# A change to a kernel

A Trainium2 kernel in raw Bass. Each change is traced through the code before it is run; then its result is given, and at the end why.

## The inputs

From the reference program:

~~~python
kernel_name = 'mk_gps_d2_gnn_r32_f13a30'
~~~

The reference program's inputs, by name, type and shape:

~~~text
x: float32 [3125, 256]
src: int32 [50000]
dst: int32 [50000]
edge_weight: float32 [50000]
L0_gnn_weight: float32 [256, 256]
L0_mix_W_qk: float32 [2, 256, 256]
L0_mix_b_qk: float32 [2, 256]
L0_mix_W_v: float32 [256, 256]
L0_mix_b_v: float32 [256]
L0_mix_gamma: float32 [256]
L0_mix_beta: float32 [256]
L0_ffn_router_w: float32 [32, 256]
L0_ffn_router_b: float32 [32]
L0_ffn_W1: float32 [32, 256, 64]
L0_ffn_b1: float32 [32, 64]
L0_ffn_W2: float32 [32, 64, 256]
L0_ffn_b2: float32 [32, 256]
L1_gnn_W_in: float32 [256, 256]
L1_gnn_b_in: float32 [256]
L1_gnn_W_agg: float32 [3, 256, 256]
L1_gnn_W_self: float32 [3, 256, 256]
L1_gnn_b_hid: float32 [3, 256]
L1_gnn_W_out: float32 [256, 256]
L1_gnn_b_out: float32 [256]
L1_mix_W_qkv: float32 [256, 768]
L1_mix_b_qkv: float32 [768]
L1_mix_W_out: float32 [256, 256]
L1_mix_b_out: float32 [256]
L1_ffn_Wr: float32 [256, 8]
L1_ffn_br: float32 [8]
L1_ffn_W1: float32 [8, 256, 512]
L1_ffn_b1: float32 [8, 512]
L1_ffn_W2: float32 [8, 512, 256]
L1_ffn_b2: float32 [8, 256]
L1_ffn_gamma: float32 [256]
L1_ffn_beta: float32 [256]
~~~

## The kernel

This version passes the check below. Parts that the changes do not touch are left out, as marked.

~~~python
from contextlib import ExitStack
import concourse.bass as bass
from concourse import mybir
F32 = mybir.dt.float32
BF16 = mybir.dt.bfloat16
F32R = mybir.dt.float32r
F16 = mybir.dt.float16
I32 = mybir.dt.int32
U32 = mybir.dt.uint32
ALU = mybir.AluOpType
ACT = mybir.ActivationFunctionType
AX = mybir.AxisListType.X
P = 128
N, D, E = 3125, 256, 50000
KD = D // P
T = -(-N // P)
TAIL = N - (T - 1) * P
NP = T * P
EC = -(-E // P)
EREST = E - (EC - 1) * P
UB = 8
UN = -(-EC // UB)
# ... lines 23 to 29 stand in the diff
RING = 8
AW = D + 1
EX, H0 = 32, 64
FT = -(-((N + EX * (P - 1)) // P) // 8) * 8
# ... lines 34 to 38 left out
LN_ASK = (1, 3, 4)
ROWTOT, POSITIONS, TABLE, EXPERT_PARTS, HEAVY_TOTAL, HEAVY_IDS, HEAVY_ROWS, HEAVY_REST, HEAVY_SEL, CHOSEN = range(1, 11)
# ... lines 41 to 46 stand in the diff
CH = [(c * 512, min(512, N - c * 512)) for c in range(-(-N // 512))]
def gps_kernel(nc, x, src, dst, edge_weight, gnn0_W, mix0_Wqk, mix0_bqk, mix0_Wv, mix0_bv, mix0_gamma,
# ... lines 49 to 51 left out
    adj = nc.dram_tensor("adj", [TRASH + SPARE, 2], F32).ap()
    adj_c = nc.dram_tensor("adj_c", [TRASH, 1], F16).ap()
    xT_d = nc.dram_tensor("xT_d", [NP, D], F32).ap()
    xs_d = nc.dram_tensor("xs_d", [FT * P, D], F32).ap()
    ys_d = nc.dram_tensor("ys_d", [FT * P, D], F32).ap()
    with ExitStack() as ctx:
# ... lines 58 to 60 left out
        def sem(name):
            if name not in sems:
                sems[name] = ctx.enter_context(nc.semaphore(name))
            return sems[name]
        misc = sb("misc", [P, 1280])
        edgeF = sb("edgeF", [P, 3 * UB * UN])
        x_sb = sb("x_sb", [P, T, D])
        rows = sb("rows", [P, T, D])
# ... lines 69 to 72 left out
        accF = sb("accF", [P, 6564])
# ... lines 74 to 78 left out
        gF = sb("gF", [P, 2048])
# ... lines 80 to 88 left out
        rowid = sb("rowid", [P, 1])
# ... lines 90 to 95 left out
        banks = [ctx.enter_context(nc.psum_tensor(f"bank{i}", [P, 512], F32)) for i in range(4)]
# ... lines 97 to 114 left out
        Kc = edgeF[:, 0:UB * UN]
        sums = edgeF[:, UB * UN:3 * UB * UN].rearrange("p (u c) -> p u c", c=2)
        valsP = edgeF[:, UB * UN:3 * UB * UN].bitcast(BF16).rearrange("p (u c) -> p u c", c=4)
        z = edgeF[:, 0:2 * D].rearrange("p (s n) -> p s n", s=2)
        hb = edgeF[:, 2 * D:4 * D].rearrange("p (s k n) -> p s k n", s=2, k=KD)
        pairs = [b.rearrange("p (n c) -> p n c", c=2)
                 for b in (hT[:, :, :].rearrange("p k n -> p (k n)"), vals[:, :, :].rearrange("p t d -> p (t d)"))]
        cpack = accF[:, 0:NP].bitcast(F16).rearrange("p (s n) -> p s n", s=2)
        into_parts = accF[:, 5888:5888 + T * T].rearrange("p (k t) -> p k t", t=T)
# ... lines 124 to 131 stand in the diff
        level, wT, res1, res2 = eR[:, EW * 13:EW * 14], *(eR[:, EW * i:EW * (i + 1)] for i in range(7, 10))
        seen = xT[:, :, :].rearrange("p k n -> p (k n)").bitcast(BF16).rearrange("p (k n) -> p k n", n=256)
        below = wB[:, 1992:1992 + 2 * (T - 1)]
        most, most_i, second = cnt[0:2 * (T - 1), 0:1], cntI[0:2 * (T - 1), 0:1], off[0:2 * (T - 1), 0:1]
        landed = eidx[0:1, 16:16 + 2 * (T - 1)].rearrange("p (c k) -> p c k", k=T - 1)
        need = endt[0:1, 0:T - 1]
        cross = gF[:, :].bitcast(BF16).rearrange("p (s b n) -> p s b n", s=2, b=2)
# ... lines 139 to 143 left out
        def same_at(n, b, a, end):
            first = sum((UB - j) * P // 2 for j in range(b))
            if n % 2 == 0:
                home = accF[:, NP + first:NP + first + (UB - b) * P // 2]
            elif b < 5:
                home = wB[:, first:first + (UB - b) * P // 2]
            else:
# ... lines 151 to 158 stand in the diff
        WqT = wA[:, 2048:2560].rearrange("p (k n) -> p k n", k=KD)
        bn = wA[:, 2560:3072].rearrange("p (k n) -> p k n", k=KD)
# ... lines 161 to 163 left out
        f_x = accF[:, 0:1024].rearrange("p (s n) -> p s n", s=4)
# ... lines 165 to 218 left out
        def pt(ap):
            return ap.rearrange("(t p) d -> p t d", p=P)
        def kp(ap):
            return ap.rearrange("(k p) n -> p k n", p=P)
        def row(ap):
            return ap.rearrange("(a n) -> a n", a=1)
# ... lines 225 to 231 stand in the diff
            return m * (t - a) // (b - a)
        def turned_count(j):
            return 16 * ((T + XR - 1 - j % XR) // XR + j // XR + 1)
        def after_product(engine, l, d):
            if d % CB == CB - 1:
                engine.wait_ge(sem("chunk_done"), (CC - 1) * (l * T - 1) + d // CB + 1)
            else:
                engine.wait_ge(sem("walked"), 10 * (l - 1) + d // 2 + 1 - (d > 9) - (d > 19))
        @block.sync
        def _(sp):
# ... lines 242 to 262 stand in the diff
            sp.dma_start(Wk, kp(mix0_Wqk[1])).then_inc(w, 16)
            sp.dma_start(Wq, kp(mix0_Wqk[0])).then_inc(w, 16)
            sp.dma_start(colb[:, 0:2], mix0_bqk[1].rearrange("(k p) -> p k", p=P), allow_slow_non_contiguous=True).then_inc(w, 16)
            sp.dma_start(colb[:, 2:4], mix0_bqk[0].rearrange("(k p) -> p k", p=P), allow_slow_non_contiguous=True).then_inc(w, 16)
            sp.dma_start(colb[:, 4:6], mix0_gamma.rearrange("(k p) -> p k", p=P), allow_slow_non_contiguous=True).then_inc(w, 16)
            sp.dma_start(colb[:, 6:8], mix0_beta.rearrange("(k p) -> p k", p=P), allow_slow_non_contiguous=True).then_inc(w, 16)
# ... lines 269 to 278 stand in the diff
                    first, others = (sp.value_load(landed[0:1, i, k:k + 1], min_val=16, max_val=16 * ((EC + 2 - i) // 3)) for i in range(2))
                else:
                    first, others = (16 * ((EC + 2 - i) // 3) for i in range(2))
# ... lines 282 to 284 left out
            def load_pairs(k):
                if k >= 2:
# ... lines 287 to 294 stand in the diff
                s = k % T
                sp.dma_start(counts[:, k % 2, :], adj_c[s * PANEL:(s + 1) * PANEL, :].rearrange("(p n) a -> p (n a)", p=P))\
                    .then_inc(sem(f"panel{k % 2}"), 16)
            sp.wait_ge(sem("zeros_stored"), 16 * ZP)
            sp.wait_ge(sem("et_done"), T)
            sp.wait_ge(sem("lam_done"), T)
            sp.wait_ge(sem("written_by"), 1)
# ... lines 302 to 322 left out
            sp.dma_start(rowb[0:1, 768:1024], row(gnn1_bout)).then_inc(w, 16)
            sp.dma_start(rowb[0:1, 1024:1280], row(mix1_bout)).then_inc(w, 16)
            sp.dma_start(first_bias, gnn1_bhid[0].rearrange("(k p) -> p k", p=P), allow_slow_non_contiguous=True).then_inc(w, 16)
            sp.dma_start(hid_bias[:, 2:6], gnn1_bhid[1:3].rearrange("l (k p) -> p (l k)", p=P), allow_slow_non_contiguous=True).then_inc(w, 16)
            sp.dma_start(qk_bias[:, 0, :], row(mix1_bqkv[D:2 * D]).to_broadcast([P, D])).then_inc(w, 16)
            sp.dma_start(qk_bias[:, 1, :], row(mix1_bqkv[0:D]).to_broadcast([P, D])).then_inc(w, 16)
# ... lines 329 to 339 left out
            for s in range(4):
                sp.wait_ge(sem(f"f_stored{s}"), 16 * FT // 4)
# ... lines 342 to 368 left out
            sp.dma_start(rowb[0:1, 512:520], row(ffn1_br)).then_inc(sem("wr_loaded"), 16)
# ... lines 370 to 382 left out
            sp.dma_start(bcast[:, :], row(ffn1_gamma).to_broadcast([P, D])).then_inc(w, 16)
            sp.dma_start(wB[:, 0:D], row(ffn1_beta).to_broadcast([P, D])).then_inc(w, 16)
            for c in range(9):
                sp.wait_ge(sem("out_ready"), c + 1)
                a, n = 3 * c, 3 if c < 8 else 0
                if n:
                    sp.dma_start(pt(out[a * P:(a + n) * P, :]), result[:, a:a + n, :]).then_inc(sem("out_stored"), 16)
                else:
                    sp.dma_start(out[a * P:N, :], result[0:TAIL, a, :]).then_inc(sem("out_stored"), 16)
            sp.wait_ge(sem("out_stored"), 16 * 9)
        @block.gpsimd
        def _(pool):
            c = sem("consts")
# ... lines 396 to 407 left out
            nc.gpsimd.tensor_scalar(rowok[:, :], rowid[:, :], float(TAIL), None, ALU.is_lt).then_inc(c, 1)
            for a, b in PARTS:
                nc.gpsimd.iota(place[:, a:b], pattern=[[1, b - a]], base=0, channel_multiplier=0).then_inc(sem("places"), 1)
            pool.wait_ge(sem("places"), 2)
            pool.wait_ge(sem("cleared"), 16 * (T + 1))
# ... lines 413 to 419 left out
            pool.wait_ge(sem("lin_taken"), 3 * T)
            nc.gpsimd.memset(f_w1[:, :, :, H0:P], 1.0).then_inc(sem("consts"), 1)
            pool.wait_ge(sem("consts"), 8)
            nc.gpsimd.memset(f_w2[H0:P, :, :], 0.0).then_inc(sem("consts"), 1)
            pool.wait_ge(sem("consts"), 9)
            nc.gpsimd.memset(f_h[H0:P, :, :], 1.0).then_inc(sem("consts"), 1)
            pool.wait_ge(sem("consts"), 10)
            pool.wait_ge(sem("zeros_stored"), 16 * ZP)
            pool.wait_ge(sem("routed"), POSITIONS)
            for t in range(T):
                pool.indirect_dma_start(xs_d, bass.IndirectOffsetOnAxis(ap=posI[0:tw(t), t:t + 1], axis=0),
                                        rows[0:tw(t), t, :], None).then_inc(sem("tokens_scattered"), 16)
# ... lines 432 to 443 left out
            for s in range(4):
                pool.wait_ge(sem(f"f_stored{s}"), 16 * FT // 4)
# ... lines 446 to 451 left out
            for g in range(3 * T):
                k = T + g
                pool.wait_ge(sem(f"panel{k % 2}"), panel_count(k))
                for c in range(CC):
                    if g >= 1:
                        if c < CC - 1:
                            pool.wait_ge(sem("chunk_done"), (CC - 1) * (g - 1) + c + 1)
# ... lines 459 to 462 left out
                    pool.wait_ge(sem("chunks"), CC * g + c + 1)
        @block.scalar
        def _(act):
            step = [0]
            def link(ins):
                step[0] += 1
                ins.then_inc(sem("act_step"), 1)
                act.wait_ge(sem("act_step"), step[0])
# ... lines 471 to 478 left out
            def take_linearT(first, chunks, dest, bias):
                for e in range(KD):
                    for c, (a, n) in enumerate(chunks):
                        i = e * len(chunks) + c
                        act.wait_ge(sem("lt_done"), first + i + 1)
                        nc.scalar.activation(dest[:, e, a:a + n], banks[2 + i % 2][:, 0:n], ACT.Identity,
                                             bias=bias[:, e:e + 1]).then_inc(sem("lt_taken"), 1)
            def square_key(k):
                act.wait_ge(sem("m_key"), k + 1)
                nc.scalar.activation(s_k2[:, k % 2, :], s_k2[:, k % 2, :], ACT.Square, accum_out=m1[:, 2:3]).then_inc(sem("m_square"), 1)
# ... lines 489 to 508 left out
            def take_rows(g):
                act.wait_ge(sem("next_done"), g + 1)
                nc.scalar.copy(rows[:, g % T, :], banks[3][:, 0:D]).then_inc(sem("next_rows"), 1)
# ... lines 512 to 532 left out
            def beside_block(g):
# ... lines 534 to 564 left out
                    take_high(l + 1, range(6, 8))
                if g in (T, 2 * T):
# ... lines 567 to 573 stand in the diff
                    u = n * UB + UB - 2 + b
                    last = nc.scalar.activation(cross[:, i, b, :], key_banks[:, (n + 1) % 2, :], ACT.Square, bias=Kc[:, u:u + 1], scale=-1.0)
                link(last)
                for b in range(2):
                    last = nc.scalar.activation(cross[:, i, b, :], cross[:, i, b, :], ACT.Relu, bias=ones[:, 0:1], scale=-1.0,
                                                accum_out=later2[:, i, b:b + 1])
                last.then_inc(sem("cross_ready"), 1)
# ... lines 581 to 598 stand in the diff
                    act.wait_ge(sem("lam_done"), t - 1)
                nc.scalar.copy(xt[0:tw(t), t % 2].rearrange("p k n -> p (k n)"), banks[t % 2][0:tw(t), 0:D])\
# ... lines 601 to 603 left out
            for k in range(KD):
                act.wait_ge(sem("mix_made"), k + 1)
                nc.scalar.copy(WqT[:, k, :], banks[k][:, 0:D]).then_inc(sem("mix_kept"), 1)
            act.wait_ge(sem("mix_made"), 2 * KD + 1)
            for k in range(KD):
                nc.scalar.copy(Mx[:, k, :], banks[2 + k][:, 0:D]).then_inc(sem("mix_kept"), 1)
# ... lines 610 to 617 stand in the diff
                    act.wait_ge(sem(f"counts_stored{k % 2}"), 16 * (k // 2))
                for t in range(T):
                    last = nc.scalar.activation(cpack[:, k % 2, t * P:(t + 1) * P], pairs[k % 2][:, t * P:(t + 1) * P, 1], ACT.Copy,
                                                accum_out=into_parts[:, k, t:t + 1])
                last.then_inc(sem("counts_packed"), 1)
                act.wait_ge(sem("counts_packed"), k + 1)
                act.dma_start(adj_c[k * PANEL:(k + 1) * PANEL, :].rearrange("(p n) a -> p (n a)", p=P), cpack[:, k % 2, :])\
# ... lines 625 to 627 left out
            act.wait_ge(sem("lin_taken"), 3 * T)
# ... lines 629 to 732 left out
        def _(dve):
            step = [0]
            V = nc.vector
            def link(ins):
                step[0] += 1
                ins.then_inc(sem("dve_step"), 1)
                dve.wait_ge(sem("dve_step"), step[0])
            def layer_norm(k, source, dest, ready, after=None, have_stats=False):
# ... lines 741 to 751 left out
                for t in range(T + 4):
                    if t < T:
                        V.tensor_scalar(dest[:, t, :], source[:, t, :], mv[:, t, 0:1], ln[:, 2, t:t + 1],
                                        ALU.subtract, ALU.mult).then_inc(sem(ready), 1)
                    if after and t >= 4:
                        after(t - 4)
            def newton(r, v, tmp):
                link(V.tensor_tensor(tmp, r, r, ALU.mult))
                link(V.tensor_tensor(tmp, tmp, v, ALU.mult))
# ... lines 761 to 772 stand in the diff
            V.tensor_tensor(order[:, 0:P], tri[:, :], ident[:, :], ALU.add)
            for b in range(UB):
                V.tensor_scalar(spare[:, b:b + 1], rowid[:, :], float(TRASH + b * P), None, ALU.add)
            dve.wait_ge(sem("edges_loaded"), 96)
            dve.wait_ge(sem("places"), 2)
            V.tensor_scalar(place, place, 18, None, ALU.logical_shift_left)
            link(V.tensor_scalar(t1, srcE, 7, None, ALU.logical_shift_right))
            V.tensor_scalar(level, t1, -1.0, float(T + 1), ALU.mult, ALU.add)
            link(V.tensor_scalar(ordered, t1, -1.0, float(T + 1), ALU.mult, ALU.add))
# ... lines 782 to 786 left out
            link(V.scalar_tensor_tensor(t1, t2, float(T), t1, ALU.mult, ALU.add))
            link(V.scalar_tensor_tensor(t1, t1, float(P), srcE, ALU.mult, ALU.add))
            A, B, C = (u.bitcast(I32) for u in unsorted)
            V.tensor_scalar(A, t1, (1 << 18) - 1, None, ALU.bitwise_and)
            V.tensor_scalar(C, wE, (1 << 15) - 1, None, ALU.bitwise_and)
            V.tensor_scalar(t2, t1, 18, None, ALU.logical_shift_right)
            link(V.tensor_scalar(B, wE, 15, (1 << 17) - 1, ALU.logical_shift_right, ALU.bitwise_and))
            link(V.tensor_scalar(t2, t2, 17, None, ALU.logical_shift_left))
            V.tensor_tensor(A, A, ordered, ALU.bitwise_or)
# ... lines 796 to 838 stand in the diff
                    u = n * UB + b
                    last = V.scalar_tensor_tensor(same_at(n, b, b, UB), key_banks[:, n % 2, b * P:UB * P], Kc[:, u:u + 1],
                                                  order[:, 0:(UB - b) * P], ALU.is_equal, ALU.mult, accum_out=later[:, n % 2, b:b + 1])
                last.then_inc(sem("same_ready"), 1)
            def merge(n):
# ... lines 844 to 846 left out
                V.tensor_tensor(off_spare, Kc[:, c], spare, ALU.subtract)
# ... lines 848 to 857 left out
                if n < UN - 1:
                    link(V.tensor_tensor(left2, left1, carry[:, i, :, :, 0], ALU.subtract))
                    link(V.tensor_copy(carry[:, i, :, :, 1], left2))
                    V.tensor_tensor(carry[:, i, :, :, 2], left2, carry[:, i, :, :, 1], ALU.subtract)\
                        .then_inc(sem("carry_ready"), 1)
            def edge_units(first, end):
                for n in range(first, end + 1):
                    if n < end:
                        find_same(n)
# ... lines 867 to 890 stand in the diff
                link(V.tensor_scalar(cntI[:, 0:nb], cntI[:, 0:nb], 7, None, ALU.logical_shift_right))
                link(V.tensor_copy(cnt[:, 0:nb], cntI[:, 0:nb]))
                link(V.tensor_tensor_scan(endt[:, 0:nb], ones[:, 0:nb], cnt[:, 0:nb], 0.0, ALU.mult, ALU.add))
                link(V.tensor_tensor(off[:, 0:nb], endt[:, 0:nb], cnt[:, 0:nb], ALU.subtract))
                link(V.tensor_scalar(off[:, 0:nb], off[:, 0:nb], float(P), -1.0, ALU.mult, ALU.add))
                link(V.tensor_tensor(off[:, 0:nb], off[:, 0:nb], pre, ALU.add))
            dve.wait_ge(sem("x_loaded"), 32)
            layer_norm(0, x_sb, rows, "normed")
            dve.wait_ge(sem("w_block0"), 11 * 16)
            for t in range(T):
                b = banks[4 + t % 2]
# ... lines 902 to 914 stand in the diff
            for k in range(KD):
                last = V.tensor_scalar(bn[:, k, :], banks[4 + k][:, 0:D], kinv[:, k:k + 1], None, ALU.mult)
# ... lines 917 to 925 left out
            for k in range(KD):
                link(V.tensor_scalar(bn[:, k, :], bn[:, k, :], bnmv[:, 2 * k:2 * k + 1], bnt[:, 4 + k:5 + k],
# ... lines 928 to 939 stand in the diff
                dve.wait_ge(sem(f"panel{k % 2}"), panel_count(k))
                if k >= 2:
                    dve.wait_ge(sem("dense_done"), k - 1)
                V.tensor_copy(wpack[:, k % 2, :], pairs[k % 2][:, :, 0]).then_inc(sem("weights_packed"), 1)
            def sum_degrees(k):
                V.tensor_reduce(deg_parts[:, k, :], pairs[k % 2][:, :, 1].rearrange("p (t a) -> p a t", a=P), AX, ALU.add)\
# ... lines 946 to 957 left out
            def take_logits(t):
                dve.wait_ge(sem("lin_done"), 2 * T + t + 1)
                V.tensor_tensor(r_lg[:, t, :], banks[4 + t % 2][:, 0:EX], rbias, ALU.add).then_inc(sem("lin_taken"), 1)
            dve.wait_ge(sem("zeros_stored"), 16 * ZP)
# ... lines 962 to 964 left out
            dve.wait_ge(sem("lin_taken"), 3 * T)
# ... lines 966 to 975 left out
            V.tensor_reduce(rowtot[:, 0:EX], r_oh, AX, ALU.add).then_inc(sem("routed"), 1)
# ... lines 977 to 991 left out
            V.tensor_copy(eidx[32:33, 0:FT], f_exp[32:33, :]).then_inc(sem("routed"), 1)
# ... lines 993 to 1008 left out
            V.tensor_reduce(rowtot[:, 0:1], into, AX, ALU.add).then_inc(sem("routed"), 1)
# ... lines 1010 to 1018 left out
            V.tensor_reduce(endt[:, 0:HS], h_work.rearrange("p t m -> p m t"), AX, ALU.add).then_inc(sem("routed"), 1)
# ... lines 1020 to 1063 left out
            dve.wait_ge(sem("f_y_ready"), FT + 2)
            V.tensor_tensor(heavy_rest, heavy_in[:, :, :, 1], heavy_near, ALU.subtract).then_inc(sem("routed"), 1)
# ... lines 1066 to 1070 left out
            def rows_out(t):
                b = banks[4 + t % 2]
                dve.wait_ge(sem("lin_done"), 3 * T + t + 1)
                V.tensor_tensor(rows[:, t, :], b[:, 0:D], gbias, ALU.add).then_inc(sem("lin_taken"), 1)
# ... lines 1075 to 1078 left out
            def cut_high(t):
                dve.wait_ge(sem("lin_taken"), 3 * T + t + 1)
# ... lines 1081 to 1085 left out
            def take_low(t):
                dve.wait_ge(sem("high_cut"), t + 1)
                V.tensor_tensor(hparts[:, t, D:2 * D], rows[:, t, :], hi_first[:, t % 4], ALU.subtract).then_inc(sem("low_done"), 1)
            dve.wait_ge(sem("heavy_stored"), 16)
            def prepare(j, i):
                a, b = GROUPS[j]
                if i < b - a:
                    t = a + i
                    dve.wait_ge(sem(f"gathered{t % RING}"), 16 * (t // RING + 1))
                    V.bn_stats(stats[:, t, :], x_sb[:, t, :]).then_inc(sem("x_added"), 1)
# ... lines 1096 to 1104 left out
                else:
                    t = a + i - (b - a) - 1
                    V.tensor_scalar(rows[:, t, :], x_sb[:, t, :], mv[:, t, 0:1], ln[:, 2, t:t + 1],
                                    ALU.subtract, ALU.mult).then_inc(sem("normed"), 1)
# ... lines 1109 to 1119 left out
            V.tensor_tensor(heavy_sel[:, :, :], iota[:, 1:HS + 1].unsqueeze(1).to_broadcast([P, T, HS]),
                            rank.unsqueeze(2).to_broadcast([P, T, HS]), ALU.is_equal).then_inc(sem("routed"), 1)
            def cut_pair(l, j):
# ... lines 1123 to 1125 left out
                V.tensor_scalar(hi_next[:, j % 2].bitcast(I32), rows[:, 2 * j:2 * j + 2, :].rearrange("p t d -> p (t d)").bitcast(I32),
                                -4096, None, ALU.bitwise_and).then_inc(sem("high_cut"), 1)
            def low_pair(l, j):
                dve.wait_ge(sem("high_cut"), T + 13 * (l - 1) + j + 1)
                after_product(dve, l, 2 * j + 1)
                V.tensor_tensor(hparts[:, 2 * j:2 * j + 2, D:2 * D], rows[:, 2 * j:2 * j + 2, :],
                                hi_next[:, j % 2].rearrange("p (t n) -> p t n", n=D), ALU.subtract).then_inc(sem("low_done"), 2)
# ... lines 1133 to 1179 left out
            def add_values(k):
                dve.wait_ge(sem("m_out"), k + 1)
                dve.wait_ge(sem("m_rows"), k + 1)
                V.tensor_tensor(x_sb[:, k, :], x_sb[:, k, :], banks[7][:, 0:D], ALU.add).then_inc(sem("m_out_taken"), 1)
# ... lines 1184 to 1219 left out
            def normalise(t):
# ... lines 1221 to 1224 left out
                V.tensor_scalar(rows[:, t, :], x_sb[:, t, :], mv[:, t, 0:1], r, ALU.subtract, ALU.mult).then_inc(sem("normed"), 1)
# ... lines 1226 to 1235 left out
            for g in range(3 * T):
# ... lines 1237 to 1254 left out
                if l == 2:
                    V.tensor_tensor(x_sb[:, s, :], x_sb[:, s, :], bias_out, ALU.add).then_inc(sem("x_biased"), 1)
# ... lines 1257 to 1273 left out
            V.tensor_scalar(ksum, ksum, 1.0 / N, None, ALU.mult).then_inc(sem("route_in"), 1)
# ... lines 1275 to 1279 left out
            def softmax8(k):
                link(V.tensor_reduce(s1, lg, AX, ALU.max))
                V.tensor_scalar(e8, lg, s1, None, ALU.subtract).then_inc(sem("asked"), 1)
# ... lines 1283 to 1299 left out
            V.tensor_scalar(top[0:1, 48:50], v8[:, 0:2], v8[:, 0:1], None, ALU.subtract).then_inc(sem("asked"), 1)
# ... lines 1301 to 1314 left out
            for c in range(9):
# ... lines 1316 to 1345 left out
                V.tensor_tensor(v, v, x_sb[:, a:b, :], ALU.add).then_inc(sem("out_ready"), 1)
        @block.tensor
        def _(pe):
# ... lines 1349 to 1366 left out
            def linear_tile(s, t, source, W, n, bias=None):
                pe.wait_ge(sem("lin_taken"), s * T + max(t - 1, 0)) if s or t >= 2 else None
# ... lines 1369 to 1378 left out
            def linearT(first, chunks, W):
                for e in range(KD):
                    for c, (a, n) in enumerate(chunks):
                        i = e * len(chunks) + c
                        if first + i >= 2:
                            pe.wait_ge(sem("lt_taken"), first + i - 1)
# ... lines 1385 to 1388 left out
            def bin_counts(nb, k):
                pe.wait_ge(sem("routed"), ROWTOT)
# ... lines 1391 to 1398 stand in the diff
                if n >= 3:
                    pe.wait_ge(sem("cross_ready"), n - 2)
                for b in range(UB):
                    u = n * UB + b
                    last = mm(key_banks[:, n % 2, b * P:(b + 1) * P], Kc[:, u:u + 1].to_broadcast([P, P]), ident[:, :],
                              start=True, stop=True)
                last.then_inc(sem("keys_spread"), 1)
# ... lines 1406 to 1421 left out
            def edge_units(first, end, between=None):
                ahead = min(end, UN - 1)
                spread_keys(first)
                spread_keys(first + 1)
                for n in range(first, end):
                    if n + 2 <= ahead:
                        spread_keys(n + 2)
                    merge_unit(n)
                    if between is not None and n == first + 1:
                        between()
                pe.wait_ge(sem("unit_ready"), end)
            def turn_counts():
                pe.wait_ge(sem("counted"), 1)
                tr(banks[0][0:2 * (T - 1), 0:P], below, ident[:, :]).then_inc(sem("turned_counts"), 1)
# ... lines 1436 to 1451 stand in the diff
                if t < T:
                    if t >= 2:
# ... lines 1454 to 1469 left out
            pe.wait_ge(sem("mix_kept"), KD)
            pe.wait_ge(sem("bn_ready"), KD)
            pe.wait_ge(sem("lt_taken"), KD * len(CH))
# ... lines 1473 to 1478 left out
                last = mm(banks[6][0:1, 0:D], colb[:, 2 + k:3 + k], bn[:, k, :], start=k == 0, stop=k == KD - 1)
            last.then_inc(sem("mix_made"), 1)
# ... lines 1481 to 1491 stand in the diff
                    pe.wait_ge(sem("dense_taken"), k - 1)
                for d in range(T):
                    last = mm(banks[k % 2][:, 0:D], wpack[:, k % 2, d * P:(d + 1) * P], rows[:, d, :],
                              start=d == 0, stop=d == T - 1)
                last.then_inc(sem("dense_done"), 1)
            pe.wait_ge(sem("lin_taken"), 2 * T)
            pe.wait_ge(sem("mix_kept"), 2 * KD + 2)
            for s in range(T):
                dense(s)
            pe.wait_ge(sem("mix_kept"), 2 * KD + 2)
# ... lines 1502 to 1513 left out
            pe.wait_ge(sem("lin_taken"), 3 * T)
# ... lines 1515 to 1564 left out
            pe.wait_ge(sem("consts"), 10)
# ... lines 1566 to 1579 left out
            for t in range(T + 2):
                if t < T:
                    transpose(2, t)
                if t >= 2:
                    u = t - 2
                    pe.wait_ge(sem("tr_taken"), 2 * T + u + 1)
                    pe.wait_ge(sem("lin_taken"), 3 * T + max(u - 1, 0))
# ... lines 1587 to 1682 left out
            def block(g):
                l, s = divmod(g, T)
                def between(d):
# ... lines 1686 to 1710 left out
                for d in range(T):
                    between(d)
                    if d % CB == 0:
                        pe.wait_ge(sem("chunks"), CC * g + d // CB + 1)
# ... lines 1715 to 1727 left out
            pe.wait_ge(sem("lin_taken"), 4 * T)
# ... lines 1729 to 1791 left out
~~~

## The check

Each version is built for the chip and then run in the instruction-level simulator with its race detector on. The run must end, and the outputs must be finite and agree with the reference within bounds. A version can fail by a data race, a semaphore race, a deadlock, NaN or inf, wrong values, a read of memory that it has not written, or a refusal by the build. The simulator fills memory that was never written with NaN and refuses most reads of bytes that still belong to an earlier tile.

## Change 1, to the kernel above

~~~diff
--- before.py
+++ after.py
@@ -23,7 +23,7 @@
 EW = UB * UN
 HALF = (UN // 2) * UB
 PARTS = ((0, HALF), (HALF, EW))
-ASIDE = (0, 6, 9, 12, 15, UN)
+EA = E // P
 PANEL = P * NP
 TRASH = T * PANEL
 SPARE = 2 * UB * P
@@ -41,6 +41,7 @@
 HS, HP = 24, 64
 PACE, ZP = 8, 14
 CC, CB = 5, 5
+SLICES = 5
 XR = 4
 EXACT = 2048.0
 CAPACITY = float(-(-N * 5 // (4 * EX1)))
@@ -124,8 +125,8 @@
         deg_parts = wA[:, 0:T * P].rearrange("p (k a) -> p k a", a=P)
         wpack = xT[:, :, :]
         ohF = oh[:, :, :].rearrange("p a b -> p (a b)")
-        zeros, order = ohF[:, 0:400], ohF[:, 512:1024].bitcast(BF16)
-        eR = rows[:, :, :].rearrange("p t w -> p (t w)")
+        zeros, row_zeros, order = gF[:, 0:NP // 2], ohF[:, 0:256], ohF[:, 512:1024].bitcast(BF16)
+        eR = accF
         srcE, dstE, wE, place, t1, t2, ordered = (eR[:, EW * i:EW * (i + 1)].bitcast(I32) for i in range(7))
         unsorted = [eR[:, EW * i:EW * (i + 1)] for i in range(7, 10)]
         arranged = [eR[:, EW * i:EW * (i + 1)] for i in range(10, 13)]
@@ -151,8 +152,6 @@
                 first -= sum((UB - j) * P // 2 for j in range(5))
                 home = accF[:, 5504 + first:5504 + first + (UB - b) * P // 2]
             return home.bitcast(BF16)[:, (a - b) * P:(end - b) * P]
-        def group_of(n):
-            return sum(n >= a for a in ASIDE[1:-1])
         W0V = wA[:, 0:1024].rearrange("p (k n) -> p k n", k=KD)
         Wk = wA[:, 1024:1536].rearrange("p (k n) -> p k n", k=KD)
         Wq = wA[:, 1536:2048].rearrange("p (k n) -> p k n", k=KD)
@@ -225,7 +224,8 @@
         def tw(t):
             return P if t < T - 1 else TAIL
         def panel_count(k):
-            return 16 * (k // 2 + 1)
+            mine = (T + 1 - k % 2) // 2
+            return 16 * (SLICES * (k // 2 + 1) if k < T else SLICES * mine + k // 2 + 1 - mine)
         def prepared(j, t):
             a, b = GROUPS[j]
             m = 2 * (GROUPS[j + 2][1] - GROUPS[j + 2][0]) + 1 if j + 2 < len(GROUPS) else 0
@@ -242,21 +242,13 @@
             ld = sem("edges_loaded")
             sp.wait_ge(sem("pads_set"), 3)
             for tile, a in ((srcE, src), (dstE, dst), (wE.bitcast(F32), edge_weight)):
-                full = (P - 1) * EC
-                sp.dma_start(tile[0:P - 1, 0:EC], a[0:full].rearrange("(p u) -> p u", u=EC)).then_inc(ld, 16)
-                sp.dma_start(tile[P - 1:P, 0:E - full], row(a[full:E])).then_inc(ld, 16)
+                sp.dma_start(tile[:, 0:EA], a[0:P * EA].rearrange("(p u) -> p u", u=EA)).then_inc(ld, 16)
+                sp.dma_start(tile[0:E - P * EA, EA:EA + 1], a[P * EA:E].rearrange("(p u) -> p u", u=1)).then_inc(ld, 16)
             def after_edges(u):
                 sp.wait_ge(sem(f"edges_added{u % 3}"), 16 * (u // 3 + 1))
             sp.wait_ge(sem("pads_set"), 4)
-            for s in range(T):
-                sp.dma_start(adj[s * PANEL:(s + 1) * PANEL, :].rearrange("(p a n) c -> p a (n c)", p=P, a=16),
-                             zeros.unsqueeze(1).to_broadcast([P, 16, 400])).then_inc(sem("cleared"), 16)
-                if s == T - 6:
-                    sp.wait_ge(sem("pads_set"), 5)
-                    sp.dma_start(x_sb[:, 0:T - 1, :], pt(x[0:(T - 1) * P, :])).then_inc(sem("x_loaded"), 16)
-                    sp.dma_start(x_sb[0:TAIL, T - 1, :], x[(T - 1) * P:N, :]).then_inc(sem("x_loaded"), 16)
-            sp.dma_start(adj[TRASH:TRASH + SPARE, :].rearrange("(p n) c -> p (n c)", p=P),
-                         zeros[:, 0:2 * SPARE // P]).then_inc(sem("cleared"), 16)
+            sp.dma_start(x_sb[:, 0:T - 1, :], pt(x[0:(T - 1) * P, :])).then_inc(sem("x_loaded"), 16)
+            sp.dma_start(x_sb[0:TAIL, T - 1, :], x[(T - 1) * P:N, :]).then_inc(sem("x_loaded"), 16)
             w = sem("w_block0")
             sp.dma_start(W0V[:, :, 0:D], kp(gnn0_W)).then_inc(w, 16)
             sp.dma_start(W0V[:, :, D:2 * D], kp(mix0_Wv)).then_inc(w, 16)
@@ -269,10 +261,16 @@
             sp.dma_start(bcast[:, :], row(mix0_bv).to_broadcast([P, D])).then_inc(w, 16)
             sp.dma_start(rw, ffn0_rw).then_inc(w, 16)
             sp.dma_start(rbias, row(ffn0_rb).to_broadcast([P, EX])).then_inc(w, 16)
+            sp.wait_ge(sem("pads_set"), 6)
+            for s in range(T):
+                sp.dma_start(adj[s * PANEL:(s + 1) * PANEL, :].rearrange("(p a n) c -> p a (n c)", p=P, a=4),
+                             zeros.unsqueeze(1).to_broadcast([P, 4, NP // 2])).then_inc(sem("cleared"), 16)
+            sp.dma_start(adj[TRASH:TRASH + SPARE, :].rearrange("(p n) c -> p (n c)", p=P),
+                         zeros[:, 0:2 * SPARE // P]).then_inc(sem("cleared"), 16)
             xs_flat = xs_d.rearrange("(p i a n) d -> p i a (n d)", p=P, i=ZP, a=4)
             for i in range(ZP):
                 after_edges(PACE * (1 + i))
-                sp.dma_start(xs_flat[:, i], zeros[:, 0:FT * D // (4 * ZP)].unsqueeze(1).to_broadcast([P, 4, FT * D // (4 * ZP)]))\
+                sp.dma_start(xs_flat[:, i], row_zeros.unsqueeze(1).to_broadcast([P, 4, FT * D // (4 * ZP)]))\
                     .then_inc(sem("zeros_stored"), 16)
             def panel_written(k):
                 if k < T - 1:
@@ -287,8 +285,10 @@
                     sp.wait_ge(sem("deg_summed"), k - 1)
                     sp.wait_ge(sem("counts_packed"), k - 1)
                 panel_written(k)
-                sp.dma_start(pairs[k % 2], adj[k * PANEL:(k + 1) * PANEL, :].rearrange("(p n) c -> p n c", p=P))\
-                    .then_inc(sem(f"panel{k % 2}"), 16)
+                panel = adj[k * PANEL:(k + 1) * PANEL, :].rearrange("(p a j n) c -> p a j (n c)", p=P, a=CC, j=SLICES)
+                home = pairs[k % 2].rearrange("p (a j n) c -> p a j (n c)", a=CC, j=SLICES)
+                for j in range(SLICES):
+                    sp.dma_start(home[:, :, j, :], panel[:, :, j, :]).then_inc(sem(f"panel{k % 2}"), 16)
             def load_panel(k):
                 if k >= T + 2:
                     sp.wait_ge(sem("chunks"), CC * (k - T - 1))
@@ -567,7 +567,7 @@
                     take_last_high(l)
             def find_across(n):
                 i = n % 2
-                act.wait_ge(sem("keys_spread"), n + 2 + group_of(n))
+                act.wait_ge(sem("keys_spread"), n + 2)
                 if n >= 2:
                     act.wait_ge(sem("sums_done"), n)
                 for b in range(2):
@@ -581,18 +581,13 @@
             def edge_units(first, end):
                 for n in range(first, min(end, UN - 1)):
                     find_across(n)
-            act.wait_ge(sem("consts"), 7)
-            act.wait_ge(sem("keys_ready"), 1)
-            edge_units(ASIDE[0], ASIDE[1])
             sqrt_of(0)
             take_transposed(0, xT)
-            edge_units(ASIDE[1], ASIDE[2])
             take_linearT(0, CH, hT, colb[:, 0:2])
             act.wait_ge(sem("kmax_ready"), 1)
             for k in range(KD):
                 nc.scalar.activation(hT[:, k, 0:N], hT[:, k, 0:N], ACT.Exp, bias=kmax[:, k:k + 1],
                                      accum_out=ksum[:, k:k + 1]).then_inc(sem("exp_ready"), 1)
-            edge_units(ASIDE[2], ASIDE[3])
             for t in range(T):
                 act.wait_ge(sem("et_done"), t + 1)
                 if t >= 2:
@@ -610,8 +605,9 @@
             nc.scalar.copy(rowb[0:1, 256:512], banks[6][0:1, 0:D]).then_inc(sem("mix_kept"), 1)
             act.wait_ge(sem("mix_made"), 2 * KD + 2)
             nc.scalar.copy(rwT, banks[0][:, 0:2 * EX].rearrange("p (k n) -> p k n", k=KD)).then_inc(sem("mix_kept"), 1)
-            edge_units(ASIDE[3], ASIDE[4])
-            edge_units(ASIDE[4], ASIDE[5])
+            act.wait_ge(sem("consts"), 7)
+            act.wait_ge(sem("keys_ready"), 1)
+            edge_units(0, UN)
             for k in range(T):
                 act.wait_ge(sem(f"panel{k % 2}"), panel_count(k))
                 if k >= 2:
@@ -761,12 +757,12 @@
                 link(V.tensor_scalar(tmp, tmp, -0.5, 1.5, ALU.mult, ALU.add))
                 link(V.tensor_tensor(r, r, tmp, ALU.mult))
             V.memset(zero_row, 0.0)
-            last_part = E - (P - 1) * EC
-            V.memset(srcE[:, last_part:EW], T * P).then_inc(sem("pads_set"), 1)
-            V.memset(dstE[:, last_part:EW], UB * P).then_inc(sem("pads_set"), 1)
-            V.memset(wE[:, last_part:EW], 0).then_inc(sem("pads_set"), 1)
+            V.memset(srcE[:, EA:EW], T * P).then_inc(sem("pads_set"), 1)
+            V.memset(dstE[:, EA:EW], UB * P).then_inc(sem("pads_set"), 1)
+            V.memset(wE[:, EA:EW], 0).then_inc(sem("pads_set"), 1)
+            V.memset(x_sb[:, T - 1, :], 0.0).then_inc(sem("pads_set"), 1)
             V.memset(zeros, 0.0).then_inc(sem("pads_set"), 1)
-            V.memset(x_sb[:, T - 1, :], 0.0).then_inc(sem("pads_set"), 1)
+            V.memset(row_zeros, 0.0).then_inc(sem("pads_set"), 1)
             V.memset(order[:, P:UB * P], 1.0)
             V.memset(valsP[:, :, 3], 1.0)
             dve.wait_ge(sem("consts"), 7)
@@ -796,43 +792,26 @@
             V.tensor_tensor(C, C, ordered, ALU.bitwise_or)
             link(V.tensor_tensor(B, B, t2, ALU.bitwise_or))
             link(V.tensor_tensor(B, B, ordered, ALU.bitwise_or))
-            for n in range(0, UN, 2):
+            for h, (a, b) in enumerate(PARTS):
+                for k in range(T - 1):
+                    last = V.tensor_scalar(seen[:, h * (T - 1) + k, 0:b - a], level[:, a:b], float(T + 1 - k), None, ALU.is_ge, ALU.add,
+                                           accum_out=below[:, h * (T - 1) + k:h * (T - 1) + k + 1])
+            last.then_inc(sem("counted"), 1)
+            def sort_round(r):
+                n = 2 * r
                 parts = ((n, *PARTS[0]), (n + 1, *PARTS[1])) if n < UN - 1 else ((n, *PARTS[1]),)
                 for u, a, b in parts:
                     for s in range(3):
                         last = V.max(out=arranged[s][:, u * UB:(u + 1) * UB], in_=unsorted[s][:, a:b])
                 link(last)
-                if n == UN - 1:
-                    break
-                for u, a, b in parts:
-                    c = u * UB
-                    for s in range(3):
-                        last = V.scalar_tensor_tensor(unsorted[s][:, a:b], unsorted[s][:, a:b], arranged[s][:, c + UB - 1:c + UB],
-                                                      unsorted[s][:, a:b], ALU.is_lt, ALU.mult)
-                link(last)
-            A, B, C = (u.bitcast(I32) for u in arranged)
-            V.tensor_scalar(t1, A, 26, None, ALU.logical_shift_right)
-            V.tensor_scalar(t2, A, (1 << 18) - 1, None, ALU.bitwise_and)
-            V.tensor_scalar(place, B, 17, 1, ALU.logical_shift_right, ALU.bitwise_and)
-            V.tensor_scalar(B, B, (1 << 17) - 1, None, ALU.bitwise_and)
-            link(V.tensor_scalar(C, C, (1 << 15) - 1, None, ALU.bitwise_and))
-            V.scalar_tensor_tensor(Kc, place, float(1 << 18), t2, ALU.mult, ALU.add)
-            link(V.tensor_scalar(B, B, 15, None, ALU.logical_shift_left))
-            V.scalar_tensor_tensor(Kc, t1, float(-PANEL), Kc, ALU.mult, ALU.add)
-            link(V.tensor_tensor(wT.bitcast(I32), B, C, ALU.bitwise_or))
-            V.tensor_scalar(Kc, Kc, float((T + 1) * PANEL), None, ALU.add)
-            link(V.tensor_copy(valsP[:, :, 0], wT))
-            link(V.tensor_tensor(res1, wT, valsP[:, :, 0], ALU.subtract))
-            link(V.tensor_copy(valsP[:, :, 1], res1))
-            link(V.tensor_tensor(res2, res1, valsP[:, :, 1], ALU.subtract))
-            V.tensor_copy(valsP[:, :, 2], res2).then_inc(sem("keys_ready"), 1)
-            for h, (a, b) in enumerate(PARTS):
-                for k in range(T - 1):
-                    last = V.tensor_scalar(seen[:, h * (T - 1) + k, 0:b - a], level[:, a:b], float(T + 1 - k), None, ALU.is_ge, ALU.add,
-                                           accum_out=below[:, h * (T - 1) + k:h * (T - 1) + k + 1])
-            last.then_inc(sem("counted"), 1)
+                if n < UN - 1:
+                    for u, a, b in parts:
+                        for s in range(3):
+                            last = V.scalar_tensor_tensor(unsorted[s][:, a:b], unsorted[s][:, a:b], arranged[s][:, (u + 1) * UB - 1:(u + 1) * UB],
+                                                          unsorted[s][:, a:b], ALU.is_lt, ALU.mult)
+                    link(last)
             def find_same(n):
-                dve.wait_ge(sem("keys_spread"), n + 1 + group_of(n))
+                dve.wait_ge(sem("keys_spread"), n + 1)
                 if n >= 1:
                     dve.wait_ge(sem("cross_ready"), n)
                 for b in range(UB):
@@ -867,24 +846,6 @@
                     if n > first:
                         merge(n - 1)
                 dve.wait_ge(sem("unit_ready"), end)
-            edge_units(ASIDE[0], 2)
-            dve.wait_ge(sem("turned_counts"), 1)
-            link(V.tensor_reduce(most, banks[0][0:2 * (T - 1), 0:P], AX, ALU.max))
-            V.tensor_scalar(second, rowid[0:2 * (T - 1), :], float(T - 1), -1.0, ALU.is_ge, ALU.add)
-            link(V.tensor_scalar(most_i, most, float(UB - 1), None, ALU.add))
-            link(V.tensor_scalar(most_i, most_i, 3, None, ALU.logical_shift_right))
-            link(V.scalar_tensor_tensor(most, most_i, 2.0, second, ALU.mult, ALU.add))
-            link(V.tensor_scalar(most_i, most, 2731.0, 700.0, ALU.mult, ALU.add))
-            link(V.tensor_scalar(most_i, most_i, 10, None, ALU.logical_shift_right))
-            V.tensor_copy(most, most_i).then_inc(sem("counted"), 1)
-            dve.wait_ge(sem("turned_counts"), 2)
-            link(V.tensor_copy(need, banks[1][0:1, 0:T - 1]))
-            link(V.tensor_tensor(need, need, banks[1][0:1, T - 1:2 * (T - 1)], ALU.max))
-            link(V.tensor_scalar(need, need, 1.0, 16.0, ALU.max, ALU.mult))
-            for i in range(2):
-                last = V.tensor_scalar(landed[0:1, i, :], need, float(16 * ((EC + 2 - i) // 3)), None, ALU.min)
-            last.then_inc(sem("written_by"), 1)
-            edge_units(2, ASIDE[1])
             def slots_of(nb, pre, total, k):
                 dve.wait_ge(sem("totals"), 1)
                 link(V.tensor_scalar(cntI[:, 0:nb], total, float(P - 1), None, ALU.add))
@@ -902,13 +863,17 @@
                 dve.wait_ge(sem("lin_done"), t + 1)
                 V.tensor_copy(rows[:, t, :], b[:, 0:D])
                 V.tensor_tensor(vals[:, t, :], b[:, D:2 * D], bcast[:, :], ALU.add).then_inc(sem("lin_taken"), 1)
+                if t % 5 == 4:
+                    sort_round(t // 5)
             dve.wait_ge(sem("lin_taken"), T)
-            edge_units(ASIDE[1], ASIDE[2])
+            for r in range(5, 10):
+                sort_round(r)
             dve.wait_ge(sem("lt_taken"), KD * len(CH))
             for k in range(KD):
                 last = V.tensor_reduce(kmax[:, k:k + 1], hT[:, k, 0:N], AX, ALU.max, negate=True)
             last.then_inc(sem("kmax_ready"), 1)
-            edge_units(ASIDE[2], ASIDE[3])
+            for r in range(10, 19):
+                sort_round(r)
             dve.wait_ge(sem("exp_ready"), KD)
             link(V.reciprocal(kinv, ksum))
             dve.wait_ge(sem("lam_done"), T)
@@ -928,12 +893,46 @@
                                      ALU.subtract, ALU.mult))
                 V.tensor_scalar(bn[:, k, :], bn[:, k, :], colb[:, 4 + k:5 + k], colb[:, 6 + k:7 + k],
                                 ALU.mult, ALU.add).then_inc(sem("bn_ready"), 1)
-            edge_units(ASIDE[3], ASIDE[4])
             for t in range(T):
                 dve.wait_ge(sem("lin_done"), T + t + 1)
                 V.tensor_tensor(x_sb[:, t, :], x_sb[:, t, :], banks[4 + t % 2][:, 0:D], ALU.add)\
                     .then_inc(sem("lin_taken"), 1)
-            edge_units(ASIDE[4], ASIDE[5])
+                if t % 4 == 3:
+                    sort_round(19 + t // 4)
+            A, B, C = (u.bitcast(I32) for u in arranged)
+            V.tensor_scalar(t1, A, 26, None, ALU.logical_shift_right)
+            V.tensor_scalar(t2, A, (1 << 18) - 1, None, ALU.bitwise_and)
+            V.tensor_scalar(place, B, 17, 1, ALU.logical_shift_right, ALU.bitwise_and)
+            V.tensor_scalar(B, B, (1 << 17) - 1, None, ALU.bitwise_and)
+            link(V.tensor_scalar(C, C, (1 << 15) - 1, None, ALU.bitwise_and))
+            V.scalar_tensor_tensor(Kc, place, float(1 << 18), t2, ALU.mult, ALU.add)
+            link(V.tensor_scalar(B, B, 15, None, ALU.logical_shift_left))
+            V.scalar_tensor_tensor(Kc, t1, float(-PANEL), Kc, ALU.mult, ALU.add)
+            link(V.tensor_tensor(wT.bitcast(I32), B, C, ALU.bitwise_or))
+            V.tensor_scalar(Kc, Kc, float((T + 1) * PANEL), None, ALU.add)
+            link(V.tensor_copy(valsP[:, :, 0], wT))
+            link(V.tensor_tensor(res1, wT, valsP[:, :, 0], ALU.subtract))
+            link(V.tensor_copy(valsP[:, :, 1], res1))
+            link(V.tensor_tensor(res2, res1, valsP[:, :, 1], ALU.subtract))
+            V.tensor_copy(valsP[:, :, 2], res2).then_inc(sem("keys_ready"), 1)
+            edge_units(0, 2)
+            dve.wait_ge(sem("turned_counts"), 1)
+            link(V.tensor_reduce(most, banks[0][0:2 * (T - 1), 0:P], AX, ALU.max))
+            V.tensor_scalar(second, rowid[0:2 * (T - 1), :], float(T - 1), -1.0, ALU.is_ge, ALU.add)
+            link(V.tensor_scalar(most_i, most, float(UB - 1), None, ALU.add))
+            link(V.tensor_scalar(most_i, most_i, 3, None, ALU.logical_shift_right))
+            link(V.scalar_tensor_tensor(most, most_i, 2.0, second, ALU.mult, ALU.add))
+            link(V.tensor_scalar(most_i, most, 2731.0, 700.0, ALU.mult, ALU.add))
+            link(V.tensor_scalar(most_i, most_i, 10, None, ALU.logical_shift_right))
+            V.tensor_copy(most, most_i).then_inc(sem("counted"), 1)
+            dve.wait_ge(sem("turned_counts"), 2)
+            link(V.tensor_copy(need, banks[1][0:1, 0:T - 1]))
+            link(V.tensor_tensor(need, need, banks[1][0:1, T - 1:2 * (T - 1)], ALU.max))
+            link(V.tensor_scalar(need, need, 1.0, 16.0, ALU.max, ALU.mult))
+            for i in range(2):
+                last = V.tensor_scalar(landed[0:1, i, :], need, float(16 * ((EC + 2 - i) // 3)), None, ALU.min)
+            last.then_inc(sem("written_by"), 1)
+            edge_units(2, UN)
             def take_dense(k):
                 dve.wait_ge(sem("dense_done"), k + 1)
             def pack_weights(k):
@@ -1391,8 +1390,6 @@
                 mm(banks[7][:, 0:nb], tri[:, :], rowtot[:, 0:nb], start=True, stop=True)
                 mm(banks[7][:, 32:32 + nb], ones[:, :], rowtot[:, 0:nb], start=True, stop=True)\
                     .then_inc(sem("totals"), 1)
-            pe.wait_ge(sem("consts"), 7)
-            pe.wait_ge(sem("keys_ready"), 1)
             def spread_keys(n):
                 if n >= 2:
                     pe.wait_ge(sem("same_ready"), n - 1)
@@ -1436,16 +1433,12 @@
                 pe.wait_ge(sem("counted"), 2)
                 mm(banks[1][0:1, 0:2 * (T - 1)], most, ident[0:2 * (T - 1), 0:2 * (T - 1)], start=True, stop=True)\
                     .then_inc(sem("turned_counts"), 1)
-            edge_units(ASIDE[0], ASIDE[1], between=turn_counts)
+            pe.wait_ge(sem("consts"), 7)
             transposes(0)
             pe.wait_ge(sem("w_block0"), 11 * 16)
             pe.wait_ge(sem("tr_taken"), T)
             linear(0, xT, W0V, 2 * D)
-            pe.wait_ge(sem("lin_taken"), T)
-            edge_units(ASIDE[1], ASIDE[2])
             linearT(0, CH, Wk)
-            pe.wait_ge(sem("lt_taken"), KD * len(CH))
-            edge_units(ASIDE[2], ASIDE[3])
             pe.wait_ge(sem("exp_ready"), KD)
             pe.wait_ge(sem("lin_taken"), T)
             for t in range(T + 1):
@@ -1481,11 +1474,12 @@
             for k in range(KD):
                 last = tr(banks[0][:, k * EX:(k + 1) * EX], rw[:, k * P:(k + 1) * P], ident[0:EX, 0:EX])
             last.then_inc(sem("mix_made"), 1)
-            pe.wait_ge(sem("mix_kept"), 2 * KD + 2)
-            edge_units(ASIDE[3], ASIDE[4])
+            pe.wait_ge(sem("mix_kept"), 2 * KD + 1)
             linear(1, xT, Mx, D, rowb[0:1, 256:512])
             pe.wait_ge(sem("lin_taken"), 2 * T)
-            edge_units(ASIDE[4], ASIDE[5])
+            pe.wait_ge(sem("mix_kept"), 2 * KD + 2)
+            pe.wait_ge(sem("keys_ready"), 1)
+            edge_units(0, UN, between=turn_counts)
             def dense(k):
                 pe.wait_ge(sem("weights_packed"), k + 1)
                 if k >= 2:
~~~

### Trace

1. The hunks in order.
   - Constants: `ASIDE` goes; `EA = E // P` = 390 and `SLICES = 5` come.
   - Views: `zeros` moves from `oh` to `gF[:, 0:NP // 2]`; `row_zeros` is `ohF[:, 0:256]`; `eR` moves from `rows` to `accF`.
   - `group_of` goes; `panel_count` changes.
   - sync: edge loads by 390 plus a remainder column; x loads earlier; clears after the weights with `pads_set` 6; pair loads in 5 slices.
   - scalar: `find_across` waits `n + 2`; all edge units run after `mix_kept`.
   - vector: pads; `counted` earlier; sorting split into `sort_round`; one run of units after linear 1.
   - tensor: the matching reorder.

2. Sizes. EC = 391, UN = ceil(391/8) = 49, EW = 392, T = 25, NP = 3200, HALF = 24*8 = 192. PARTS are (0,192) and (192,392). The highest `eR` slice used is `level`, EW*13 to EW*14 = 5096 to 5488, inside accF's 6564 columns. `into_parts` starts at 5888, clear of it. `zeros` has 1600 columns inside gF's 2048.

3. Edge load. 128*390 = 49920, so E - P*EA = 80. The first DMA fills columns 0:390 of 128 partitions; the second fills column 390 of partitions 0:80. The pads cover columns 390:392 on all partitions, set before `pads_set` 3. Six DMAs give 96, and `edges_loaded` 96 is what DVE awaits. `[0:80, EA:EA+1]` against a `(p u)` view with u=1 is a one-element row per partition. Edge order within the graph changes, but every edge is present once. Do sums depend on order? Duplicates are summed, so only rounding moves.

4. `pads_set` order. DVE issues src, dst, w, x_sb, zeros, row_zeros: counts 1 to 6. SP waits 3, then 4 before loading x, then 6 before clears. Could a count of 4 be met by other increments? All are on DVE in order, and completion on one strict FIFO engine follows order. x_sb's memset is fourth, so the wait is right. Closed.

5. `zeros` in gF. `cross` is the same gF, written by `find_across` on ACT, which must follow the clears reading `zeros`. ACT now waits `keys_ready` and `keys_spread`; is there an order with the `cleared` DMAs? Previously `zeros` lay in `oh`, with no such clash. `cross[:, i, b, :]` as BF16 [2,2,n]: 4096 bf16 over 4, n = 1024, covering all of gF. The clears read columns 0:1600, so the write overlaps the region the DMA reads.
   ACT's printed path before unit 0: `sqrt_of`, `take_transposed`, `take_linearT`, exp, `mix_kept`, `consts` 7, `keys_ready` 1. No `cleared` wait is printed there. Is `cleared` awaited by DVE, PE or SP on the way? The printed wait is only on Pool: `pool.wait_ge(sem("cleared"), 16 * (T + 1))`, count 26 DMAs. Pool then scatters edges, after `unit_ready`, which does not order ACT's first `cross` writes.

6. Does some chain place `cross` after the clears? ACT's `find_across(0)` waits `keys_spread` 2, from PE, which waits `keys_ready` and `mix_kept`. PE waits `w_block0` 11*16, whose DMAs are issued before the clears on SP. Clears are then issued after `pads_set` 6. DVE between: `sort_round`, `lin_done`, `bn_ready`; none waits `cleared`. x loads precede the clears too. So no printed chain holds ACT's write of `cross` behind completion of the clear DMAs.
   The omitted lines could hold such a wait: `edge_units`' neighbours, 471 to 478, and 601 to 603 on ACT; 741 to 751, 782 to 786 and 917 to 925 on DVE; 1454 to 1469 on PE. Those lines are unchanged by the diff, and there was no need for a `cleared` wait in the old code outside Pool.

7. When would they meet in time? The clears are 26 DMAs of 128 x 4 x 1600 x 4 bytes: 3.3 MB each, 25 of them 82 MB. At about 358 to 436 GB/s by the Trainium skill's DMA page, that is about 190 to 230 us. The work before `keys_ready` is 50 rounds' worth of max on three streams, the matmuls and exp: the rounds are 25 passes of 6 max and 6 updates on about 200 columns, roughly 300 to 400 ns each, over 100 us, plus linears. The two spans are comparable, and either way nothing orders them, so a detector that goes by order would flag an overlap of gF.

8. Is another reader of gF ordered? For these accesses the race test is by semaphore order. Does SP after clears signal something ACT waits on? SP's zero stores wait on `edges_added`, which come later. No.

9. `accF` reuse. `same_at` for even n writes accF from NP = 3200 onwards: sum of (8-j)*64 for eight blocks = 2304, so 3200 to 5504. `eR` holds srcE to t2 at 0:2352, `ordered` 2352:2744, `unsorted` 2744:3920, `arranged` 3920:5096, `level` 5096:5488. `find_same` runs on DVE after `keys_ready`, and `arranged` is last read into wT on DVE with links. wT, res1, res2 at 7 to 9 (2744 to 3920) are linked or finish in order; `valsP[:, :, 2]` reads res2 and increments `keys_ready`, PE waits it and DVE waits `keys_spread`. Closed.
   `cpack` at 0:3200 is written by ACT after `panel`, closed by Pool's chain. For odd n and b<5, `home` is in wB, first up to 30*64 = 1920, below `below` at 1992. b>=5 lies at 5504 onwards, 384 columns to 5888.

10. `below` and `seen`. `seen` is xT, written early now, before `take_transposed(0, xT)` on ACT writes xT. PE transposes need only x and `consts`; ACT's xT writes wait on PE. DVE writes `seen` after `edges_loaded`, then `layer_norm`. `transposes(0)` uses `rows`, normed by DVE after `counted`, so a normed wait would order it. Its lines are left out, but linear 0 needs xT from normed rows. `below` at wB 1992:2040 persists until `turn_counts`; no printed line overwrites those columns before.

11. Banks. `turn_counts` writes banks 0 and 1 after `mix_kept` 2KD+2, which frees them. DVE's `most` reads follow `turned_counts`. The `cnt`, `off` and `eidx` slices are as before. Linear 1 now waits 2KD+1, rowb copied; `rwT` is awaited before units.

12. Sort rounds. t = 4, 9, 14, 19, 24 give rounds 0 to 4; then 5 to 9; 10 to 18; then t = 3, 7, ..., 23 give 19 to 24. Round 24 has n = 48, a single part. All 25 run.

13. `panel_count`. For k = 0, mine = 13 and 16*5; k = 24: 16*65. k = 26: 65 + 14 - 13 = 66. k = 25 (odd, mine 12): 60 + 13 - 12 = 61. These agree with five increments per pair panel. Intermediate slices share a semaphore, but waits ask only for the full total; parity panels are gated by `k - 1` waits.

14. Slice shape: 25 x 128 pairs a partition is 3200, split a=5, j=5, n=128. `home[:, :, j, :]` is [P,5,256], matching.

15. Weighing. Slots, counts, rounds and loads close. The one open place is gF: the clears' source `zeros` against ACT's `cross` writes, with no printed wait on `cleared` between them. Against it stands only that Pool alone waits `cleared`. `find_across(2)` waits `sums_done`, from PE, but no printed wait ties that to `cleared` either. The forecast is a race on gF, possible wrong clears with it, reported first as unordered access.

Verdict before the run: it fails with a data race (chance of passing: 30 in 100).

### Result

The version failed with a data race.

~~~text
RaceCondition: Single-core race (core 0)
WRITE(gF) without proper synchronization with prior op READ(gF) that updates cleared to 400, but this WRITE only waited on cleared >= 0. The prior op is SDMA packets on HWDGE queue of SP (qSPDynamicHW) engines 0,1,2,3,4,5,6,7,8,9,10,11,12,13,14,15 (#43 on engine 0).
Prior Instruction I-101 :  SP DMACopy out=[dt.float32@adj_set+19660800:[[1600, 512], [1, 1], [1, 1600]]] in=[dt.float32@gF_set:[[2048, 128], [0, 4], [1, 1600]]] queue=qSPDynamicHW mode=Copy oob_is_err=True cce_op=AluOpType.bypass single_packet=False ant_dge_precooked=False  update:S[cleared]+=16
Current Instruction I-4905 : ACT Activation wait:S[keys_spread]>=2 out=[dt.bfloat16@gF_set:[[4096, 128], [1, 1024]]] in=[dt.float32@key_banks_set+1024:[[2048, 128], [1, 1024]], dt.float32@edgeF_set+6:[[1176, 128], [1, 1]], -1, 0] func=ActivationFunctionType.Square 
~~~

## Trying a fix

Steps 5 and 6 found this fault. `I-101` is the clear of panel 24, the 25th, raising `cleared` to 400; `I-4905` is the first `cross` write of `find_across(0)`, behind `keys_spread` 2. ACT needs 416, since the `TRASH` clear reads `zeros` too.

~~~diff
--- before.py
+++ after.py
@@ -608,4 +608,5 @@
             act.wait_ge(sem("consts"), 7)
             act.wait_ge(sem("keys_ready"), 1)
+            act.wait_ge(sem("cleared"), 16 * (T + 1))
             edge_units(0, UN)
             for k in range(T):
~~~

All 26 clears must have read `zeros` before ACT first writes `cross`, so every later unit is covered as well. The clears depend on `pads_set` 6 and on nothing ACT does in its units, so the wait closes no cycle. The full total 416 leaves no uncounted increment. What may remain is a second fault behind this one, in the five-slice panel loads or the moved `accF` views; the printed orders there seem sound. Chance of passing: 77 in 100.

The patched version passed the check.

The pass confirms that one wait for the full count orders ACT's `cross` writes behind all clears (the patched version was not run on a chip). It cures the fault and adds no needless order, since the first write already overlaps what each clear reads. It gives up the overlap of the clears with ACT's units from `find_across(0)` on; the rest of the change stays. A home for `zeros` outside `gF` would serve too, if one is free.

## Why change 1 failed

The rule: an engine may rewrite a buffer that a DMA reads only when the write is ordered behind that DMA's completion, here by a wait for its full count, made on the engine's own path or on a path that it waits for. Before the change `zeros` lay in `ohF[:, 0:400]`, memory that `cross` never wrote, so ACT's `cross` writes needed no order behind the clears.

A chip can be harmed too: the Trainium skill's overview and DMA pages have engines and DMAs ordered by semaphores, so a late clear could copy squares of key differences into `adj`.

The trace in hindsight. Steps 5 and 6 decided it. Step 7 is false: "50 rounds' worth of max" should be 49 units, 24 rounds of two and one of one; "25 passes of 6 max and 6 updates" holds for 24 rounds, while the last has 3 max and no update. Its "26 DMAs of 128 x 4 x 1600 x 4 bytes" is false too: only the 25 panel clears have that size, and the spare clear moves 128 x 32 x 4 bytes, or 16 KiB. Step 6 admitted left-out lines on ACT, DVE and PE; the run settles that none of them waits for the clears on ACT's behalf. Steps 5 and 9 guessed Pool's chain, and step 10 the `transposes` lines, which are left out; its "need only x and `consts`" also contradicts its next claim that `transposes(0)` uses `rows`. Step 7's durations are estimates, not run.

To carry over. When a DMA's source is moved into a buffer that another engine writes, look for a wait that covers the full count of every DMA that reads it, on that engine's own path or on one that it waits for, before the first write that overlaps.
